# A change to a kernel

A Trainium2 kernel in Tile for eight cores. Each change is traced through the code before it is run; then its result is given, and at the end why.

## The inputs

From the reference program:

~~~python
kernel_name = 'mk_conv_preact_d1_conv_nchw768_a461b6'
_drawn_inputs = setup_float32
def setup_float32(seed: int = 0):
    np.random.seed(seed)
    _w = jnp.asarray
    def _rec_inputs():
        import jax
        import jax.numpy as jnp
        _gk = jax.random.key(0)
        x = -0.0001538 + 1 * jax.random.normal(jax.random.fold_in(_gk, 1), (8, 768, 32, 32), jnp.float32)
        return x
    x = _rec_inputs()
    def _L0_conv_setup():
        import jax, jax.numpy as jnp
        import numpy as np
        HEADS = 12
        key = jax.random.key(0)
        ks = jax.random.split(key, 5)
        B, C, H, W = (8, 768, 32, 32)
        s = 1.0 / np.sqrt(C)
        x = jax.random.normal(ks[0], (B, C, H, W), dtype=jnp.float32)
        Wq = jax.random.normal(ks[1], (C, C), dtype=jnp.float32) * s
        Wk = jax.random.normal(ks[2], (C, C), dtype=jnp.float32) * s
        Wv = jax.random.normal(ks[3], (C, C), dtype=jnp.float32) * s
        Wp = jax.random.normal(ks[4], (C, C), dtype=jnp.float32) * s
        return {'x': x, 'Wq': Wq, 'Wk': Wk, 'Wv': Wv, 'Wp': Wp}
    _L0_conv_all = _L0_conv_setup()
    _L0_conv_in = {k: v for k, v in _L0_conv_all.items() if k in ('Wq', 'Wk', 'Wv', 'Wp', )}
    del _L0_conv_all
    return {
        "x": x,
        "L0_conv_Wq": _L0_conv_in["Wq"],
        "L0_conv_Wk": _L0_conv_in["Wk"],
        "L0_conv_Wv": _L0_conv_in["Wv"],
        "L0_conv_Wp": _L0_conv_in["Wp"],
    }
def setup_float32(seed=0):
    import zlib
    import numpy as np
    out = dict(_drawn_inputs(seed))
    spreads = {}
    factors = {}
    for name, (base, spread) in spreads.items():
        noise = np.random.default_rng([zlib.crc32(name.encode()), seed]).standard_normal(out[name].shape)
        drawn = base * np.exp(spread * noise) if base else spread * noise
        out[name] = jnp.asarray(drawn.astype(out[name].dtype))
    for name, factor in factors.items():
        out[name] = (out[name] * factor).astype(out[name].dtype)
    return out
def setup_inputs():
    return {k: jnp.asarray(v).astype(jnp.bfloat16) for k, v in setup_float32(0).items()}
~~~

## The kernel

This version passes the check below.

~~~python
from contextlib import ExitStack
import ml_dtypes
import numpy as np
import concourse.bass as bass
import concourse.tile as tile
from concourse import bass_isa, mybir
from concourse.kernels.custom_comms.operand import get_peer_info
from concourse.libnrt import PhysicalAddress
from concourse.replica_groups import logical_to_physical_core_id
BF = mybir.dt.bfloat16
F32 = mybir.dt.float32
I32 = mybir.dt.int32
AF = mybir.ActivationFunctionType
ALU = mybir.AluOpType
AX = mybir.AxisListType
ENG = mybir.EngineType
CHUNKS = [(0, 512), (512, 256), (768, 256)]
SAFE = 1120.0
def input_shard_spec():
    return {"x": (("core_a", "core_b", "hbm"), None, None, None)}
def kernel(tc, ins, outs):
    nc = tc.nc
    xd = ins["x"].rearrange("o (p j) h w -> p (o j) (h w)", j=6)
    outd = outs[0].rearrange("b (p j) h w -> p b j (h w)", j=6)
    wd = {k: ins["L0_conv_W" + k] for k in "qkvp"}
    ident_d = nc.inline_tensor(np.eye(128).astype(ml_dtypes.bfloat16), name="ident_c")
    grp = np.kron(np.eye(32), np.full((4, 4), 1.0 / 24)).astype(np.float32)
    grp_d = nc.inline_tensor(grp, name="grp_c")
    es = ExitStack()
    pers = es.enter_context(tc.sbuf_pool(name="pers", bufs=1))
    psS = es.enter_context(tc.psum_pool(name="psS", bufs=2))
    psV = es.enter_context(tc.psum_pool(name="psV", bufs=1))
    psM = es.enter_context(tc.psum_pool(name="psM", bufs=2))
    ptp = es.enter_context(tc.sbuf_pool(name="ptp", bufs=6))
    atp = es.enter_context(tc.sbuf_pool(name="atp", bufs=7))
    smp = es.enter_context(tc.sbuf_pool(name="smp", bufs=2))
    sqp = es.enter_context(tc.sbuf_pool(name="sqp", bufs=6))
    xsp = es.enter_context(tc.sbuf_pool(name="xsp", bufs=1))
    early = ExitStack()
    ep = early.enter_context(tc.sbuf_pool(name="early", bufs=1))
    x = pers.tile([128, 6, 1024], BF, name="x")
    ident = pers.tile([128, 128], BF, name="ident")
    Gm = pers.tile([128, 128], F32, name="G")
    kT = pers.tile([128, 6, 1024], BF, name="kT")
    qT = pers.tile([128, 6, 1024], BF, name="qT")
    V = pers.tile([128, 8, 12, 65], BF, name="V")
    aT = pers.tile([128, 6, 1024], BF, name="aT")
    WpT = pers.tile([128, 6, 768], BF, name="WpT")
    xn = pers.tile([128, 6, 1024], BF, name="xn")
    WT = {"q": pers.tile([128, 6, 768], BF, name="WTq")}
    for k in "kv":
        WT[k] = ep.tile([128, 6, 768], BF, name="WT" + k)
    Wn = {k: ep.tile([128, 24, 192], BF, name="Wn" + k) for k in "kqvp"}
    ok = pers.tile([128, 3, 6], F32, name="ok")
    okc = pers.tile([128, 3], F32, name="okc")
    flag = {c: pers.tile([128, 1], I32, name="flag%d" % c) for c in (0, 1)}
    kn = pers.tile([128, 6], F32, name="kn")
    def load_w(k, c0, c1):
        for P in range(4):
            if k == "p":
                src = wd[k].rearrange("(C k) (ci P i) -> P k C ci i", k=32, P=4, i=32)[P]
                for ci in range(6):
                    nc.sync.dma_start(out=Wn[k][32 * P : 32 * P + 32, c0:c1, 32 * ci : 32 * ci + 32], in_=src[:, c0:c1, ci, :])
            else:
                src = wd[k].rearrange("(C k) (P e) -> P k C e", k=32, P=4)[P]
                nc.sync.dma_start(out=Wn[k][32 * P : 32 * P + 32, c0:c1, :], in_=src[:, c0:c1, :])
    PEW = [("k", 0), ("q", 0), ("v", 0), ("v", 1), ("v", 2)]
    Wf = {u: ep.tile([128, 768], BF, name="Wf%s%d" % u) for u in PEW}
    nc.sync.dma_start(out=ident[:], in_=ident_d[:, :])
    for j in range(6):
        nc.sync.dma_start(out=x[:, j, :], in_=xd[:, j, :])
    for k, t in PEW[:2]:
        nc.sync.dma_start(out=Wf[(k, t)][:], in_=wd[k][128 * t : 128 * t + 128, :])
    nc.sync.dma_start(out=Gm[:], in_=grp_d[:, :])
    for k, t in PEW[2:]:
        nc.sync.dma_start(out=Wf[(k, t)][:], in_=wd[k][128 * t : 128 * t + 128, :])
    load_w("k", 4, 12)
    load_w("q", 4, 12)
    load_w("k", 12, 24)
    load_w("q", 12, 24)
    load_w("v", 12, 24)
    load_w("p", 0, 24)
    epst = pers.tile([128, 1], F32, name="epst")
    nc.gpsimd.memset(epst[:], 1e-5)
    warm = pers.tile([128, 1], F32, name="warm")
    nc.scalar.activation(warm[:], epst[:], AF.Sqrt)
    sel = {"k": pers.tile([128, 2], BF, name="selk"), "q": pers.tile([128, 2], BF, name="selq")}
    for k, val in (("k", 1.0), ("q", 64.0)):
        nc.gpsimd.memset(sel[k][:], 0.0)
        for h in range(2):
            nc.gpsimd.memset(sel[k][64 * h : 64 * h + 64, h : h + 1], val)
    nc.gpsimd.memset(V[:, :, :, 64:65], 1.0)
    nc.gpsimd.memset(aT[:], 0.0)
    def wt_unit(k, t):
        def go():
            if k == "p":
                src = Wn[k][:, 4 * t : 4 * t + 4, :].rearrange("p C (j i) -> p j C i", j=6)
                dst = WpT
            else:
                src = Wn[k][:, 4 * t : 4 * t + 4, :].rearrange("p C (i j) -> p j C i", j=6)
                dst = WT[k]
            for j in range(6):
                nc.vector.transpose(dst[:, j, 128 * t : 128 * t + 128], src[:, j])
        return go
    ms = tc.manual_schedule(engines={ENG.PE, ENG.Activation, ENG.DVE})
    ms.__enter__()
    DT, AT = (0, 2, 4, 5), (1, 3)
    st = pers.tile([128, 8, 6], F32, name="st")
    sa = pers.tile([128, 4], F32, name="sa")
    junk = ep.tile([128, 1024], BF, name="junk")
    for i, j in enumerate(DT):
        for h in range(2):
            nc.vector.bn_stats(st[:, 2 * i + h, :], x[:, j, 512 * h : 512 * h + 512])
    for i, j in enumerate(AT):
        nc.scalar.activation(junk[:], x[:, j, :], AF.Copy, accum_out=sa[:, i : i + 1])
        nc.scalar.activation(junk[:], x[:, j, :], AF.Square, accum_out=sa[:, 2 + i : 3 + i])
    wu = psV.tile([128, 512], F32, name="pv1")
    def warm_pe(n):
        for _ in range(n):
            nc.tensor.matmul(wu[:], ident[:], x[:, 0, 0:512], start=True, stop=True)
    def pe_wt(u, pool, name):
        k, t = u
        pm = pool.tile([128, 6, 128], BF, name=name)
        for j in range(6):
            nc.tensor.transpose(pm[:, j, :], Wf[u][:, j:768:6], ident[:])
        return WT[k][:, :, 128 * t : 128 * t + 128], pm[:]
    warm_pe(10)
    for u in PEW[:2]:
        d, s = pe_wt(u, psM, "mt")
        nc.scalar.activation(d, s, AF.Copy)
    vw = [pe_wt(PEW[2], psS, "S"), pe_wt(PEW[3], psS, "S")]
    nc.scalar.activation(*vw[0], AF.Copy)
    sb = pers.tile([128, 2], F32, name="sb")
    nc.vector.tensor_reduce(sb[:], sa[:].rearrange("p (s i) -> p s i", i=2), axis=AX.X, op=ALU.add)
    nc.vector.tensor_scalar(sb[:], sb[:], 1.0 / 1024, None, op0=ALU.mult)
    mv = pers.tile([128, 2], F32, name="mv")
    nc.vector.bn_aggr(mv[:], st[:])
    m2 = pers.tile([128, 2], F32, name="m2")
    nc.vector.scalar_tensor_tensor(mv[:, 1:2], mv[:, 0:1], mv[:, 0:1], mv[:, 1:2], op0=ALU.mult, op1=ALU.add)
    nc.vector.scalar_tensor_tensor(m2[:], mv[:], 4.0, sb[:], op0=ALU.mult, op1=ALU.add)
    gps = psV.tile([128, 2], F32, name="pv0")
    nc.tensor.matmul(gps[:], Gm[:], m2[:], start=True, stop=True)
    warm_pe(4)
    gs = pers.tile([128, 2], F32, name="gs")
    nc.vector.tensor_copy(gs[:], gps[:])
    nvar = pers.tile([128, 1], F32, name="nvar")
    nc.vector.scalar_tensor_tensor(nvar[:], gs[:, 0:1], gs[:, 0:1], gs[:, 1:2], op0=ALU.mult, op1=ALU.subtract)
    sd = pers.tile([128, 1], F32, name="sd")
    nc.scalar.activation(sd[:], nvar[:], AF.Sqrt, bias=epst[:], scale=-1.0)
    rstd = pers.tile([128, 1], F32, name="rstd")
    nc.vector.reciprocal(rstd[:], sd[:])
    nmr = pers.tile([128, 1], F32, name="nmr")
    nc.vector.scalar_tensor_tensor(nmr[:], gs[:, 0:1], -1.0, rstd[:], op0=ALU.mult, op1=ALU.mult)
    XO = (0, 1, 2, 3, 4, 5)
    for h in range(2):
        cs = slice(512 * h, 512 * h + 512)
        for j in XO:
            if j in (2, 5):
                nc.scalar.activation(xn[:, j, cs], x[:, j, cs], AF.Identity, bias=nmr[:], scale=rstd[:])
            else:
                nc.vector.tensor_scalar(xn[:, j, cs], x[:, j, cs], gs[:, 0:1], rstd[:], op0=ALU.subtract, op1=ALU.mult)
    nc.scalar.activation(*vw[1], AF.Copy)
    nc.scalar.activation(warm[:], epst[:], AF.Exp)
    def evac_k(pair, n0, w, pm):
        nc.vector.tensor_copy(kT[:, pair, n0 : n0 + w], pm)
    def evac_q(pair, n0, w, pm):
        nc.scalar.activation(qT[:, pair, n0 : n0 + w], pm, AF.Copy, scale=0.125)
    def qk_unit(k, pair, n0, w):
        def go():
            pm = psM.tile([128, w], F32, name="mt")
            for j in range(6):
                nc.tensor.matmul(pm[:], WT[k][:, j, pair * 128 : pair * 128 + 128], xn[:, j, n0 : n0 + w], start=j == 0, stop=j == 5)
            (evac_k if k == "k" else evac_q)(pair, n0, w, pm[:])
            sq_unit(k, pair, n0, w)
        return go
    def v_unit(half, mt):
        def go():
            pm = psM.tile([128, 6, 64], F32, name="mt")
            for j in range(6):
                nc.tensor.matmul(pm[:], xn[:, j, mt * 128 : mt * 128 + 128], WT["v"][:, j, half * 384 : half * 384 + 384], start=j == 0, stop=j == 5)
            nc.vector.tensor_copy(V[:, mt, half * 6 : half * 6 + 6, 0:64], pm[:])
        return go
    sqs = {}
    def sq_unit(k, pair, n0, w):
        t = sqp.tile([128, w], BF, name="sq")
        src = (kT if k == "k" else qT)[:, pair, n0 : n0 + w]
        nc.vector.tensor_tensor(t[:], src, src, op=ALU.mult)
        sqs[(k, pair, n0)] = t
    def norm_unit(pair):
        def go():
            pm = psM.tile([128, 24], F32, name="mt")
            for i, (k, n0) in enumerate((("k", 0), ("k", 512), ("q", 0))):
                for b in range(4):
                    o = 8 * i + 2 * b
                    nc.tensor.matmul(pm[:, o : o + 2], sqs[(k, pair, n0)][:, 128 * b : 128 * b + 128], sel[k][:], start=True, stop=True)
            m = smp.tile([128, 2], F32, name="nm")
            nc.vector.tensor_reduce(m[:, 0:1], pm[:, 0:16], axis=AX.X, op=ALU.max)
            nc.vector.tensor_reduce(m[:, 1:2], pm[:, 16:24], axis=AX.X, op=ALU.max)
            a = smp.tile([128, 2], F32, name="na")
            nc.gpsimd.partition_all_reduce(a[:], m[:], 128, bass_isa.ReduceOp.max)
            nc.vector.tensor_scalar(ok[:, 0, pair : pair + 1], a[:, 0:1], a[:, 1:2], SAFE, op0=ALU.add, op1=ALU.is_le)
            nc.vector.tensor_copy(kn[:, pair : pair + 1], a[:, 0:1])
        return go
    def norm_hi_unit(pair):
        def go():
            pm = psM.tile([128, 2, 4], F32, name="mt")
            for b in range(4):
                nc.tensor.matmul(pm[:, b // 2, 2 * (b % 2) : 2 * (b % 2) + 2], sqs[("q", pair, 512)][:, 128 * b : 128 * b + 128], sel["q"][:], start=True, stop=True)
            m = smp.tile([128, 2], F32, name="nm")
            nc.vector.tensor_reduce(m[:], pm[:], axis=AX.X, op=ALU.max)
            a = smp.tile([128, 2], F32, name="na")
            nc.gpsimd.partition_all_reduce(a[:], m[:], 128, bass_isa.ReduceOp.max)
            nc.vector.tensor_scalar(ok[:, 1:3, pair], a[:], kn[:, pair : pair + 1], SAFE, op0=ALU.add, op1=ALU.is_le)
        return go
    def exact(n0, w):
        with tc.For_i(0, 6, 1) as pi:
            ks = xsp.tile([128, 1024], BF, name="xk")
            nc.vector.tensor_copy(ks[:], kT[:, bass.ds(pi, 1), :])
            with tc.For_i(0, w, 128) as nn:
                qs = xsp.tile([128, 128], BF, name="xq")
                nc.vector.tensor_copy(qs[:], qT[:, bass.ds(pi, 1), bass.ds(nn + n0, 128)])
                at = xsp.tile([128, 128], BF, name="xat")
                for h in range(2):
                    r = slice(64 * h, 64 * h + 64)
                    sp = [psM.tile([128, 512], F32, name="mt") for _ in range(2)]
                    mx = xsp.tile([128, 2], F32, name="mx")
                    z = xsp.tile([128, 2], F32, name="z")
                    for i in range(2):
                        nc.tensor.matmul(sp[i][:], qs[r, :], ks[r, 512 * i : 512 * i + 512], start=True, stop=True)
                        nc.vector.tensor_reduce(mx[:, i : i + 1], sp[i][:], axis=AX.X, op=ALU.max)
                    nm = xsp.tile([128, 1], F32, name="xnm")
                    nc.vector.tensor_scalar(nm[:], mx[:, 0:1], mx[:, 1:2], -1.0, op0=ALU.max, op1=ALU.mult)
                    p = xsp.tile([128, 2, 512], BF, name="xp")
                    for i in range(2):
                        nc.scalar.activation(p[:, i, :], sp[i][:], AF.Exp, bias=nm[:], accum_out=z[:, i : i + 1])
                    tp = psM.tile([128, 8, 128], BF, name="mt")
                    for mt in range(8):
                        nc.tensor.transpose(tp[:, mt, :], p[:, mt // 4, 128 * (mt % 4) : 128 * (mt % 4) + 128], ident[:])
                    pt = xsp.tile([128, 8, 128], BF, name="xpt")
                    nc.vector.tensor_copy(pt[:], tp[:])
                    o = psM.tile([128, 64], F32, name="mt")
                    for mt in range(8):
                        nc.tensor.matmul(o[:], pt[:, mt, :], V[:, mt, bass.ds(2 * pi + h, 1), 0:64], start=mt == 0, stop=mt == 7)
                    rz = xsp.tile([128, 1], F32, name="xrz")
                    nc.vector.tensor_tensor(rz[:], z[:, 0:1], z[:, 1:2], op=ALU.add)
                    nc.vector.reciprocal(rz[:], rz[:])
                    nc.vector.tensor_scalar(at[:, r], o[:], rz[:], None, op0=ALU.mult)
                tq = psM.tile([128, 128], BF, name="mt")
                nc.tensor.transpose(tq[:], at[:], ident[:])
                nc.vector.tensor_copy(aT[:, bass.ds(pi, 1), bass.ds(nn + n0, 128)], tq[:])
    gate = {}
    def guard_flag(g, cs):
        a, b = cs[0], cs[-1] + 1
        nc.vector.tensor_reduce(okc[:, a : a + 1], ok[:, a:b, :], axis=AX.XY, op=ALU.min)
        for c in cs[1:]:
            nc.vector.tensor_copy(okc[:, c : c + 1], okc[:, a : a + 1])
        nc.vector.tensor_copy(flag[g][:], okc[:, a : a + 1])
    def guard_load(g):
        gate[g] = nc.values_load(flag[g][0:1, 0:1], min_val=0, max_val=1)
    def guard(g, cs):
        with tc.If(gate[g] == 0, preferred_fallthrough_block=False):
            exact(CHUNKS[cs[0]][0], sum(CHUNKS[c][1] for c in cs))
    macros = []
    for c, (n0, w) in enumerate(CHUNKS):
        nbs = w // 128
        for pair in range(6):
            blocks = [(mt, nb) for mt in range(8) for nb in range(nbs)]
            slots = [blocks[i : i + 4] for i in range(0, len(blocks), 4)]
            for i in range(0, len(slots), 2):
                macros.append((c, pair, slots[i : i + 2], i == 0, i + 2 >= len(slots)))
    NM = len(macros)
    first, last, fmt = {}, {}, {}
    for i, (c, pair, sl, _, _) in enumerate(macros):
        first.setdefault((c, pair), i)
        last[(c, pair)] = i
        for q in sl:
            for mt, nb in q:
                fmt.setdefault((c, pair, mt), i)
    nph1 = first[(1, 0)]
    order = []
    def add(dl, ea, cost, fn):
        order.append((dl, len(order) + 1000 * len(state), ea, cost, fn))
    state, pvt, attn = {}, {}, {}
    seq = []
    for t in range(1, 6):
        seq += [("k", t), ("q", t)]
        if t == 2:
            seq += [("v", 3), ("v", 4), ("v", 5)]
    seq += [("p", t) for t in range(6)]
    for i, (k, t) in enumerate(seq):
        add(0.9 * i + (1 if i else 0), max(0, int(0.9 * i)), 0, wt_unit(k, t))
    for mt in range(2, 8):
        add(fmt[(0, 0, mt)] + 1, 0, 1180, v_unit(0, mt))
    for mt in range(8):
        add(fmt[(0, 3, mt)] + 0.9, 0, 1180, v_unit(1, mt))
    now = [0]
    def then(unit, dl, cost, fn):
        def go():
            unit()
            add(dl, now[0] + 1, cost, fn)
        return go
    for pair in range(6):
        f = first[(0, pair)]
        if pair:
            add(f - 2, max(0, f - 6), 1580, qk_unit("k", pair, 0, 512))
            add(f - 2, max(0, f - 6), 1580, qk_unit("k", pair, 512, 512))
            add(f - 2, max(0, f - 6), 1580, then(qk_unit("q", pair, 0, 512), f - 1, 350, norm_unit(pair)))
        f = first[(1, pair)]
        add(f - 2, nph1 - 6 + pair // 2, 1580, then(qk_unit("q", pair, 512, 512), f - 1, 120, norm_hi_unit(pair)))
    G = {0: last[(0, 5)] + 1, 1: first[(1, 5)] + 4}
    for g, cs in ((0, [0]), (1, [1, 2])):
        for dt, f in ((-3, lambda g=g, cs=cs: guard_flag(g, cs)), (-2, lambda g=g: guard_load(g)), (0, lambda g=g, cs=cs: guard(g, cs))):
            add(G[g] + dt, G[g] + dt, 0, f)
    def tr_unit(c, pair):
        n0, w = CHUNKS[c]
        nbs = w // 128
        def go():
            pm = psM.tile([128, w], BF, name="mt")
            for nb in range(nbs):
                nc.tensor.transpose(pm[:, nb * 128 : nb * 128 + 128], attn[(c, pair)][:, nb, :], ident[:])
            d = aT[:, pair, n0 : n0 + w]
            nc.vector.scalar_tensor_tensor(d, pm[:], okc[:, c : c + 1], d, op0=ALU.mult, op1=ALU.add)
        return go
    for c, (n0, w) in enumerate(CHUNKS):
        for pair in range(6):
            e = max(last[(c, pair)] + 2, G[min(c, 1)] + 0.5 + pair // 2)
            add(e + 0.5, e, 66 * w / 128, tr_unit(c, pair))
    def S_mms(k):
        c, pair, slots, _, _ = macros[k]
        n0, w = CHUNKS[c]
        for si, sl in enumerate(slots):
            sp = psS.tile([128, 2, 512], F32, name="S")
            runs = []
            for i, (mt, nb) in enumerate(sl):
                if runs and runs[-1][0] == mt:
                    runs[-1][3] += 1
                else:
                    runs.append([mt, nb, i, 1])
            for mt, nb, i, cnt in runs:
                for h in range(2):
                    r = slice(64 * h, 64 * h + 64)
                    nc.tensor.matmul(
                        sp[:, h, i * 128 : (i + cnt) * 128],
                        kT[r, pair, mt * 128 : mt * 128 + 128],
                        qT[r, pair, n0 + nb * 128 : n0 + (nb + cnt) * 128],
                        start=True, stop=True,
                    )
            pt = ptp.tile([128, 2, 512], BF, name="PT")
            nc.scalar.activation(pt[:], sp[:], AF.Exp, scale=ok[:, c, pair : pair + 1])
            state[(k, si)] = pt
    def PV_mms(k):
        c, pair, slots, isf, isl = macros[k]
        n0, w = CHUNKS[c]
        nbs = w // 128
        if isf:
            pvt[0] = psV.tile([128, nbs, 65], F32, name="pv0")
            pvt[1] = psV.tile([128, nbs, 65], F32, name="pv1")
        for si, sl in enumerate(slots):
            pt = state.pop((k, si))
            for i, (mt, nb) in enumerate(sl):
                for h in range(2):
                    nc.tensor.matmul(
                        pvt[h][:, nb, :],
                        pt[:, h, i * 128 : i * 128 + 128],
                        V[:, mt, 2 * pair + h, :],
                        start=(mt == 0 and nb == 0), stop=(mt == 7 and nb == nbs - 1),
                        skip_group_check=True,
                    )
        if isl:
            at = atp.tile([128, nbs, 128], BF, name="attn")
            for h in range(2):
                rc = smp.tile([128, nbs, 1], F32, name="rc%d" % h)
                nc.vector.reciprocal(rc[:], pvt[h][:, :, 64:65])
                nc.vector.tensor_tensor(at[:, :, 64 * h : 64 * h + 64], pvt[h][:, :, 0:64], rc[:].to_broadcast([128, nbs, 64]), op=ALU.mult)
            attn[(c, pair)] = at
    def proj_unit(c, j, n0, w):
        def go():
            pm = psM.tile([128, w], F32, name="mt")
            for ci in range(6):
                nc.tensor.matmul(pm[:], WpT[:, ci, j : 768 : 6], aT[:, ci, n0 : n0 + w], start=ci == 0, stop=ci == 5)
            nc.vector.tensor_tensor(x[:, j, n0 : n0 + w], pm[:], x[:, j, n0 : n0 + w], op=ALU.add)
        return go
    pk = psM.tile([128, 512], F32, name="mt")
    pq = psM.tile([128, 512], F32, name="mt")
    for j in XO:
        nc.tensor.matmul(pk[:], WT["k"][:, j, 0:128], xn[:, j, 0:512], start=j == 0, stop=j == 5)
        nc.tensor.matmul(pq[:], WT["q"][:, j, 0:128], xn[:, j, 0:512], start=j == 0, stop=j == 5)
    evac_k(0, 0, 512, pk[:])
    evac_q(0, 0, 512, pq[:])
    sq_unit("k", 0, 0, 512)
    sq_unit("q", 0, 0, 512)
    d, s = pe_wt(PEW[4], psS, "S")
    nc.vector.tensor_copy(d, s)
    qk_unit("k", 0, 512, 512)()
    wt_unit(*seq[0])()
    order.remove(min(order))
    v_unit(0, 0)()
    v_unit(0, 1)()
    norm_unit(0)()
    def pump(k, lim, budget):
        used = 0.0
        while True:
            order.sort()
            f = next((g for g in order if g[2] <= k), None)
            if f is None or (f[0] > lim and used >= budget):
                break
            order.remove(f)
            f[4]()
            used += f[3]
    rvs = {}
    unborn = {c: 36 * CHUNKS[c][1] * 0.513 for c in (0, 1)}
    for k in range(NM):
        now[0] = k
        if k == nph1:
            early.close()
            lp = es.enter_context(tc.sbuf_pool(name="late", bufs=1))
            for c, (n0, w) in enumerate(CHUNKS):
                for j in range(6):
                    rvs[(c, j)] = lp.tile([128, 7, w], BF, name="rv_%d_%d" % (c, j))
        for c in (0, 1):
            if k == max(last[(c, 5)] + 2, G[c] + 4):
                unborn.pop(c)
                for j in range(6):
                    add(NM + 1, k, 6 * CHUNKS[c][1] * 0.513, proj_unit(c, j, *CHUNKS[c]))
        S_mms(k)
        if k:
            PV_mms(k - 1)
        if k < nph1:
            rem = sum(f[3] for f in order if f[2] < nph1)
            pump(k, k + 1, rem / (nph1 - k))
        else:
            rem = sum(f[3] for f in order if f[2] < NM) + sum(unborn.values())
            pump(k, k + 1, rem / (NM - k))
    PV_mms(NM - 1)
    pump(NM + 10, NM + 10, 0)
    for j in range(6):
        proj_unit(2, j, *CHUNKS[2])()
    ms.__exit__(None, None, None)
    pieces = [(c, j) for c in range(len(CHUNKS)) for j in range(6)]
    with tc.collective(replica_groups=[list(range(8))], shared_outs=[rvs[p][:] for p in pieces], sems=len(pieces)) as cc:
        for arm in tc.SwitchCoreId([ENG.Pool, ENG.SP], n=128):
            r = arm.logical % 8
            base = arm.logical - r
            pas = [PhysicalAddress.from_phys(logical_to_physical_core_id(base + i, arm.node_id_4), node_id=arm.node_id_4) for i in range(8)]
            if r == 0:
                cc.wait_entry_barrier(synchronizes=[rvs[p][:] for p in pieces])
                infos = [get_peer_info(pas[i], pas[0]) for i in range(1, 8)]
                tot = sum(bin(i.peer_dma_mask).count("1") for i in infos)
                for i, (c, j) in enumerate(pieces):
                    n0, w = CHUNKS[c]
                    nc.sync.dma_start(out=outd[:, 0, j, n0 : n0 + w], in_=x[:, j, n0 : n0 + w])
                    cc.wait_inc(cc.sems[i], tot, acquire=[rvs[(c, j)][:]])
                    nc.sync.dma_start(out=outd[:, 1:8, j, n0 : n0 + w], in_=rvs[(c, j)][:])
            else:
                pi = get_peer_info(pas[r], pas[0])
                for i, (c, j) in enumerate(pieces):
                    n0, w = CHUNKS[c]
                    cc.remote_dma(rvs[(c, j)][:, r - 1, :], x[:, j, n0 : n0 + w], remote_sem=cc.sems[i], pid=pi.peer_pid, routing_id=pi.peer_routing_id, dma_engine_mask=pi.peer_dma_mask)
    es.close()
~~~

## The check

Each version is built for the chip and then run in the instruction-level simulator with its race detector on. The run must end, and the outputs must be finite and agree with the reference within bounds. A version can fail by a data race, a semaphore race, a deadlock, NaN or inf, wrong values, a read of memory that it has not written, or a refusal by the build. The simulator fills memory that was never written with NaN and refuses most reads of bytes that still belong to an earlier tile. Tile gives a tile its slot at its first write; tiles of one tag take their slots in the order in which the code first writes them, while other ready work may be reordered; a deadlock over slots is found when the kernel is built.

## Change 1, to the kernel above

~~~diff
--- before.py
+++ after.py
@@ -178,7 +178,7 @@
             pm = psM.tile([128, 6, 64], F32, name="mt")
             for j in range(6):
                 nc.tensor.matmul(pm[:], xn[:, j, mt * 128 : mt * 128 + 128], WT["v"][:, j, half * 384 : half * 384 + 384], start=j == 0, stop=j == 5)
-            nc.vector.tensor_copy(V[:, mt, half * 6 : half * 6 + 6, 0:64], pm[:])
+            nc.scalar.activation(V[:, mt, half * 6 : half * 6 + 6, 0:64], pm[:], AF.Copy)
         return go
     sqs = {}
     def sq_unit(k, pair, n0, w):
@@ -198,9 +198,13 @@
             nc.vector.tensor_reduce(m[:, 1:2], pm[:, 16:24], axis=AX.X, op=ALU.max)
             a = smp.tile([128, 2], F32, name="na")
             nc.gpsimd.partition_all_reduce(a[:], m[:], 128, bass_isa.ReduceOp.max)
-            nc.vector.tensor_scalar(ok[:, 0, pair : pair + 1], a[:, 0:1], a[:, 1:2], SAFE, op0=ALU.add, op1=ALU.is_le)
-            nc.vector.tensor_copy(kn[:, pair : pair + 1], a[:, 0:1])
-        return go
+            nas[(0, pair)] = a
+        return go
+    nas = {}
+    def norm_cmp(pair):
+        a = nas.pop((0, pair))
+        nc.vector.tensor_scalar(ok[:, 0, pair : pair + 1], a[:, 0:1], a[:, 1:2], SAFE, op0=ALU.add, op1=ALU.is_le)
+        nc.vector.tensor_copy(kn[:, pair : pair + 1], a[:, 0:1])
     def norm_hi_unit(pair):
         def go():
             pm = psM.tile([128, 2, 4], F32, name="mt")
@@ -210,8 +214,11 @@
             nc.vector.tensor_reduce(m[:], pm[:], axis=AX.X, op=ALU.max)
             a = smp.tile([128, 2], F32, name="na")
             nc.gpsimd.partition_all_reduce(a[:], m[:], 128, bass_isa.ReduceOp.max)
-            nc.vector.tensor_scalar(ok[:, 1:3, pair], a[:], kn[:, pair : pair + 1], SAFE, op0=ALU.add, op1=ALU.is_le)
-        return go
+            nas[(1, pair)] = a
+        return go
+    def norm_hi_cmp(pair):
+        a = nas.pop((1, pair))
+        nc.vector.tensor_scalar(ok[:, 1:3, pair], a[:], kn[:, pair : pair + 1], SAFE, op0=ALU.add, op1=ALU.is_le)
     def exact(n0, w):
         with tc.For_i(0, 6, 1) as pi:
             ks = xsp.tile([128, 1024], BF, name="xk")
@@ -286,10 +293,11 @@
         seq += [("k", t), ("q", t)]
         if t == 2:
             seq += [("v", 3), ("v", 4), ("v", 5)]
-    seq += [("p", t) for t in range(6)]
     for i, (k, t) in enumerate(seq):
         add(0.9 * i + (1 if i else 0), max(0, int(0.9 * i)), 0, wt_unit(k, t))
-    for mt in range(2, 8):
+    for t in range(6):
+        add(13 + 1.5 * t, int(13 + 1.5 * t), 0, wt_unit("p", t))
+    for mt in range(3, 8):
         add(fmt[(0, 0, mt)] + 1, 0, 1180, v_unit(0, mt))
     for mt in range(8):
         add(fmt[(0, 3, mt)] + 0.9, 0, 1180, v_unit(1, mt))
@@ -302,12 +310,12 @@
     for pair in range(6):
         f = first[(0, pair)]
         if pair:
-            add(f - 2, max(0, f - 6), 1580, qk_unit("k", pair, 0, 512))
-            add(f - 2, max(0, f - 6), 1580, qk_unit("k", pair, 512, 512))
-            add(f - 2, max(0, f - 6), 1580, then(qk_unit("q", pair, 0, 512), f - 1, 350, norm_unit(pair)))
+            add(f - 2.5, max(0, f - 6), 1580, qk_unit("k", pair, 0, 512))
+            add(f - 2.5, max(0, f - 6), 1580, qk_unit("k", pair, 512, 512))
+            add(f - 2.5, max(0, f - 6), 1580, then(qk_unit("q", pair, 0, 512), f - 1.5, 350, then(norm_unit(pair), f - 0.5, 0, lambda p=pair: norm_cmp(p))))
         f = first[(1, pair)]
-        add(f - 2, nph1 - 6 + pair // 2, 1580, then(qk_unit("q", pair, 512, 512), f - 1, 120, norm_hi_unit(pair)))
-    G = {0: last[(0, 5)] + 1, 1: first[(1, 5)] + 4}
+        add(f - 2.5, nph1 - 6 + pair // 2, 1580, then(qk_unit("q", pair, 512, 512), f - 1.5, 120, then(norm_hi_unit(pair), f - 0.5, 0, lambda p=pair: norm_hi_cmp(p))))
+    G = {0: last[(0, 5)] + 1, 1: first[(1, 5)] + 3}
     for g, cs in ((0, [0]), (1, [1, 2])):
         for dt, f in ((-3, lambda g=g, cs=cs: guard_flag(g, cs)), (-2, lambda g=g: guard_load(g)), (0, lambda g=g, cs=cs: guard(g, cs))):
             add(G[g] + dt, G[g] + dt, 0, f)
@@ -397,6 +405,8 @@
     v_unit(0, 0)()
     v_unit(0, 1)()
     norm_unit(0)()
+    v_unit(0, 2)()
+    norm_cmp(0)
     def pump(k, lim, budget):
         used = 0.0
         while True:
@@ -421,7 +431,7 @@
             if k == max(last[(c, 5)] + 2, G[c] + 4):
                 unborn.pop(c)
                 for j in range(6):
-                    add(NM + 1, k, 6 * CHUNKS[c][1] * 0.513, proj_unit(c, j, *CHUNKS[c]))
+                    add(NM + 1, k + (2.5, 0.8)[c] * j, 6 * CHUNKS[c][1] * 0.513, proj_unit(c, j, *CHUNKS[c]))
         S_mms(k)
         if k:
             PV_mms(k - 1)
~~~

### Trace

1. The diff, hunk by hunk.
 - `v_unit`: the evacuation of `pm` (psM, tag "mt") into `V` moves from VectorE to ScalarE.
 - `norm_unit` and `norm_hi_unit`: the comparisons that write `ok` and `kn` move into `norm_cmp` and `norm_hi_cmp`. The "na" tile (smp, 2 slots) is held through `nas`.
 - Queue: the "p" transposes get dl 13 + 1.5t. The queued `v_unit(0, mt)` start at mt 3. The qk entries go from dl f - 2 to f - 2.5, the norm entries from f - 1 to f - 1.5, and comparisons come at f - 0.5. `G[1]` goes from +4 to +3.
 - Prologue: `v_unit(0, 2)()` and `norm_cmp(0)` are added after `norm_unit(0)()`.
 - `proj_unit` entries get staggered earliest times.

2. The `V` evacuation. `nc.scalar.activation(V[...], pm[:], AF.Copy)` reads fp32 PSUM and writes bf16 SBUF. The Trainium skill's PSUM page allows ScalarE to read PSUM, and the narrow-write rule concerns PSUM destinations only. Shapes are [128, 6, 64] on both sides. Legal.

3. Macro numbers. Chunk 0 has nbs = 4, so 32 blocks, 8 slots and 4 macros per pair: first[(0,p)] = 4p, last[(0,5)] = 23. Chunks 1 and 2 have 2 macros per pair: first[(1,p)] = 24 + 2p, first[(2,p)] = 36 + 2p. nph1 = 24 and NM = 48.

4. Is `ok` written before `S_mms` uses it as scale? For chunk 0, pair p, the q entry has dl 4p - 2.5 and is forced at k = 4p - 3, since `pump` forces dl <= k + 1. `then` gives the norm ea 4p - 2 with dl 4p - 1.5, so it runs at k = 4p - 2. The comparison runs at k = 4p - 1, before `S_mms(4p)`. For chunk 1 the chain ends at k = 23 + 2p at the latest. Pair 0 is covered by the direct `norm_cmp(0)`, and `kn` is written by `norm_cmp` well before `norm_hi_cmp`. Closed.

5. Guards. G[0] = 24, with the flag at k = 21, after `norm_cmp(5)` at k <= 19. G[1] = 34 + 3 = 37, with the flag at k = 34, after `norm_hi_cmp(5)` at k <= 33. Chunk 1 `tr_unit`s have e = 37.5 to 39.5 and run after the guard at 37. Live "attn" tiles reach 7 at k = 38 (six of chunk 1 plus (2,0)), equal to bufs = 7. Closed.

6. Projections. Chunk 1 entries are added at k = max(37, 41) = 41, and its last `tr_unit` is forced at k = 40. Chunk 0 entries are added at 28 and its last `tr_unit` runs at 27. Staggered entries that remain are taken by `pump(NM + 10, ...)`. Closed.

7. "p" transposes. The last has dl 20.5 and ea 20, so it is forced at k = 20, before `early.close()` at k = 24 frees `Wn`. `WpT` is first needed from k = 28. Closed.

8. `order.remove(min(order))` must remove seq[0], which has dl 0. The next lowest is now dl 1.5 (pair 1, f = 4), so the correct entry is removed and `wt_unit("k", 1)` has been called directly. Closed.

9. Do the moved qk deadlines still fall behind the weight transposes they need? Entries run in the sort order of dl. The transposes have `0.9 * i + (1 if i else 0)`: k1 is done, q1 (i = 1) has 1.9, k2 2.8, q2 3.7, v3 to v5 4.6 to 6.4, k3 7.3, q3 8.2, k4 9.1, q4 10.0, k5 10.9, q5 11.8. The qk entries now have 4p - 2.5: pair 1 has 1.5, pair 2 5.5, pair 3 9.5, pair 4 13.5, pair 5 17.5. Pairs 2 to 5 stay behind their transposes. For pair 1 the old dl was 2, behind q1 at 1.9. The new dl, 1.5, is in front of it.

10. Running the pump for pair 1.
 - k = 0: the costs with ea < 24 are 13 v units × 1180 = 15340, 15 qk units × 1580 = 23700 and 6 high q units × 1580 = 9480, together 48520. The budget is 48520 / 24, about 2022, and lim is 1. The first eligible entry is `qk_unit("k", 1, 0, 512)` at 1.5: used 0 is below the budget, so it runs. The second k unit runs at used 1580. The third entry, the q unit at 1.5, meets `f[0] > lim and used >= budget` with used 3160, so the loop breaks. `wt_unit("q", 1)` at 1.9 is not reached.
 - k = 1: lim is 2. The lowest dl is the q unit of pair 1, 1.5, ea 0. It runs first. Only then does `wt_unit("q", 1)` at 1.9 run.

11. What does that q unit read? `WT[k][:, j, pair * 128 : pair * 128 + 128]` with k = "q" and pair = 1 is `WTq[:, j, 128:256]`. The writers of `WTq` before it are `pe_wt(("q", 0), ...)`, which returns `WT[k][:, :, 128 * t : 128 * t + 128]` with t = 0, columns 0 to 127. `PEW` holds no ("q", 1), and the prologue calls `wt_unit` only for ("k", 1). So columns 128 to 255 have no writer traced before this matmul.

12. Could the schedule put the transpose first all the same? PE and DVE are under `tc.manual_schedule`, and dependencies come from the traced order: the later VectorE transpose becomes a write after the read. It waits for the matmul rather than the other way round, so this is an ordered early read and not a race. `WTq` sits in `pers`, a pool opened first and never closed before the end, so the bytes hold no earlier tile; they were never written. Its slot exists already through the t = 0 write, so no slot deadlock arises.

13. Remaining places. The "na" tag has two slots and its comparisons follow one or two macros later on VectorE, with no wait on a third tile in front of them. `norm_unit(0)` then `norm_cmp(0)` is in order. The second-half v units need v3 to v5, last ea 5; at k = 1 to 4 forced work (qk and v units, over 2300 each at k = 2 and 3) uses the budget before dl 12.9 is reached. These close.

14. Weighing. The one fault is certain on every schedule: at macro 1 the pair 1 q matmul takes stationary weights from `WTq[:, :, 128:256]` before `wt_unit("q", 1)` writes them. The bytes are NaN fill, so the `qT` columns that this q unit writes would carry NaN if the run went on. The first event is the read of never-written memory; a report worded as NaN is the nearest alternative. The forecast is a failure by that read.

Verdict before the run: it reads memory that it has not written, or goes out of bounds (chance of passing: 3 in 100).

### Result

The version read memory that it had not written, or went out of bounds.

~~~text
concourse.bass_interp.WorkerFailure: Worker process crashed during simulation: 1 (exit code 1), 2 (exit code 1), 3 (exit code 1), 4 (exit code 1), 5 (exit code 1), 6 (exit code 1), 7 (exit code 1), 8 (exit code 1)
Worker 1 raised RuntimeError: Attempt to read data for sbuf tensor WTq_133 (id: 15) accessed memory that's uninitialized
(The other workers' errors are in this exception's `raised`, and on stderr.)
~~~

## Trying a fix

Steps 9 to 12 found this: `WTq_133` is `WTq`, whose columns 128 to 255 the pair 1 q matmul reads before `wt_unit("q", 1)`. Its deadline 1.9 must fall below 1.5; lowering the transposes' offset keeps the earlier qk deadlines.

~~~diff
--- before.py
+++ after.py
@@ -295,5 +295,5 @@
             seq += [("v", 3), ("v", 4), ("v", 5)]
     for i, (k, t) in enumerate(seq):
-        add(0.9 * i + (1 if i else 0), max(0, int(0.9 * i)), 0, wt_unit(k, t))
+        add(0.9 * i + (0.5 if i else 0), max(0, int(0.9 * i)), 0, wt_unit(k, t))
     for t in range(6):
         add(13 + 1.5 * t, int(13 + 1.5 * t), 0, wt_unit("p", t))
~~~

The q1 transpose gets 1.4, before 1.5, so macro 0 takes it first; `seq[0]` keeps the least deadline, 0. The near risk is pair 3: q3 becomes eligible at macro 7, its q unit at 6. At macro 6 a norm and one k unit use 1930 of a budget near 1795, so the pump stops in time. Pairs 2, 4 and 5 and the second-half v units follow their transposes. No tile or space is added, so a pass is likely. Chance of passing: 88 in 100.

The patched version passed the check.

The run confirms that the read of unwritten weights is gone and that no other fault shows in the simulator; the patched version was not run on a chip. The patch cures the fault and undoes no line of the change; it moves twelve weight-transpose deadlines half a macro forward. The margin for pair 1 is only 0.1, and pair 3's q unit still rests on the budget: a stated requirement, or earliest time 6 for its transpose, would mend it.

## Why change 1 failed

The rule comes from the code: `pump` sorts `order` by deadline and each time calls the first unit in that order whose earliest time has come, so the calls decide which access is traced first. For pair 1 only the deadline kept the q projection behind the transpose that writes its weights, since both have earliest time 0. Before the change, 2 against 1.9 protected these lines.

A chip would be harmed too (not run): the traced order puts the read before the write, so pair 1 queries for columns 0 to 511 would come from whatever SBUF held.

The trace in hindsight. The forecast of the trace was right. Steps 9 to 11 decided it, and their sum and budget at k = 0 hold on a recount.

Step 13 is false in "at k = 1 to 4 forced work": at k = 4 the only forced entry is the `("v", 3)` transpose, cost 0. The two pair 2 k units at 5.5 run on the budget, 3160 against about 1894, so its conclusion stands.

Step 9 compared deadlines only. `("q", 3)` has earliest time 7 while the pair 3 q unit has 6. In the failing version and in the patched version alike, the work left at k = 6 is 32310 over 18 macros, and the pump stops before that q unit, so the ordering still holds.

The result settles that the read is reported first, not NaN.

To carry over. When a deadline moves in a list that is sorted into issue order, compare it with the deadline and earliest time of every entry that writes its operands or reads its results, and run the first trips of the pump with the real budget, because a gap of 0.1 can be the only thing that orders them.
